# A change to a kernel

A Trainium2 kernel in raw Bass. Each change is traced through the code before it is run; then its result is given, and at the end why.

## The inputs

The reference program's inputs, by name, type and shape:

~~~text
x: float32 [2, 256, 512]
ctx_4096: float32 [2, 512, 512]
L0_attn_norm_w: float32 [512]
L0_attn_in_proj_w: float32 [18560, 512]
L0_attn_conv_w: float32 [10240, 4]
L0_attn_conv_b: float32 [10240]
L0_attn_dt_bias: float32 [128]
L0_attn_A_log: float32 [128]
L0_attn_Dp: float32 [128]
L0_attn_gnorm_w: float32 [8192]
L0_attn_out_proj_w: float32 [512, 8192]
L0_xattn_x1_scale: float32 [1]
L0_xattn_x1_zp: float32 [1]
L0_xattn_x2_scale: float32 [1]
L0_xattn_x2_zp: float32 [1]
L0_ffn_up: float32 [16, 32, 128]
L0_ffn_down: float32 [16, 128, 32]
L0_ffn_perm: int32 [512]
~~~

## The kernel

This version passes the check below. Parts that the changes do not touch are left out, as marked.

~~~python
from contextlib import ExitStack
import concourse.bass as bass
from concourse import mybir
F32 = mybir.dt.float32
F32R = mybir.dt.float32r
BF16 = mybir.dt.bfloat16
I32 = mybir.dt.int32
ALU = mybir.AluOpType
ACT = mybir.ActivationFunctionType
AX_X = mybir.AxisListType.X
P = 128
BATCH, SEQ, D = 2, 256, 512
TOK = BATCH * SEQ
TT = TOK // P
DK = D // P
GROUPS, HEADS, HD = 8, 128, 64
GH = HEADS // GROUPS
INNER = HEADS * HD
GC = INNER // GROUPS
CT = GC // P
NIN = 2 + 2 * CT
NCONV = 2 + CT
TAPS = 4
PAR = TAPS + 1
EPS = 1e-5
W_RING, RAW_RING = 6, 3
WO_RING, RAWO_RING = 4, 2
CTX = 512
FH, FD, FM = 16, 32, 128
MAGIC = 1.5 * 2.0 ** 23
def since(base, i, ring):
    return base + max(i + 1 - ring, 0)
def wait(eng, sem, value):
    if isinstance(value, int) and value <= 0:
        return
    eng.wait_ge(sem, value)
def decoder_layer(nc, x, ctx_in, w_in, w_dt, w_out, conv_par, norm_w, dt_bias, a_log, d_skip,
                  gnorm, quant, up, down, perm, perm_by_part, out):
    acs_dram = nc.dram_tensor("acs_parts", [3, HEADS, TOK], BF16, kind="Internal").ap()
    with ExitStack() as ctx:
        def sb(name, shape, dt=F32):
            return ctx.enter_context(nc.sbuf_tensor(name, shape, dt))
        def psum(name, shape):
            return ctx.enter_context(nc.psum_tensor(name, shape, F32))
        def sem(name):
            return ctx.enter_context(nc.semaphore(name))
# ... lines 47 to 51 left out
        w_lo = sb("w_lo", [P, W_RING, DK * P], F32R)
        rawo = sb("rawo", [P, RAWO_RING, D])
        wo_hi = sb("wo_hi", [P, WO_RING, D], F32R)
        wo_lo = sb("wo_lo", [P, WO_RING, D], F32R)
        hid = sb("hid", [P, CT, TOK])
        gate = sb("gate", [P, CT, TOK])
# ... lines 58 to 74 left out
        ident = sb("ident", [P, P])
        ones = sb("ones", [P, 1])
        convp = sb("convp", [P, GROUPS, NCONV * PAR])
        curc = sb("curc", [P, NCONV * PAR])
# ... lines 79 to 127 left out
        s_tf = sem("turn_free")
        s_rows = sem("rows_loaded")
        s_df = sem("diff_ready")
        s_cl = sem("diff_clamped")
        s_exp = sem("exp_done")
        s_ma = sem("decay_a_ready")
        s_mb = sem("decay_b_ready")
        s_y = sem("y_ready")
        s_z1 = sem("y_free")
        s_z = sem("z_done")
        s_zhi = sem("z_hi_done")
        s_zlo = sem("z_lo_done")
        s_sq = sem("square_done")
        s_sqs = sem("square_sum_done")
        s_ss = sem("token_sum_ready")
        s_ms = sem("mean_square_done")
        s_r = sem("rms_done")
        s_ou = sem("wo_used")
        s_oin = sem("out_in_ready")
        s_ofi = sem("out_added_in")
        s_of = sem("out_added")
        s_cur = sem("in_params")
        s_curs = sem("ssd_params")
        s_v = sem("vector_step")
        s_var = sem("variances")
        s_rst = sem("input_rstds")
        s_nt = sem("normed_tile")
        s_nT = sem("normed_turned")
        s_nhi = sem("normed_hi")
        s_nlo = sem("normed_lo")
        s_u = sem("layernormed")
        s_res = sem("residual_started")
        s_dt = sem("dt_projected")
        s_dtv = sem("dt_vector")
        s_dta = sem("dt_scalar")
        s_dtt = sem("dt_turned")
        s_dtT = sem("dt_kept")
        s_skip = sem("skip_spread")
        s_rows1 = sem("rows_of_ones")
        s_vt = sem("vector_tap")
        s_pa = sem("prologue_scalar")
        s_pp = sem("prologue_gpsimd")
        s_acs = sem("acs_stored")
        s_dtw = sem("dt_weights_split")
        s_perm = sem("perm_loaded")
        s_iota = sem("numbers_ready")
        s_ctx = [sem(f"context_loaded{c}") for c in range(BATCH * DK)]
        s_cs = sem("context_scaled")
        s_q2 = sem("context_quantised")
        s_ffw = sem("ffn_loaded")
        s_tp = sem("take_put_ready")
        s_uph = sem("up_hi_done")
        s_upl = sem("up_lo_done")
        s_cq = sem("q2_sums_ready")
        s_ev = sem("variance_ready")
        s_ep = sem("rstd_ready")
        s_aff = sem("quant_scales")
        s_x1 = sem("norm_scaled")
        s_q1 = sem("norm_quantised")
        s_q1t = sem("q1_turned")
        s_q1a = sem("q1T_kept_scalar")
        s_q1v = sem("q1T_kept_vector")
        s_rs = sem("q1_sums_ready")
        s_rq = sem("row_terms_ready")
        s_pr = sem("product_ready")
        s_px = sem("row_terms_added")
        s_f = sem("features")
        s_ft = sem("features_turned")
        s_fhi = sem("features_hi")
        s_flo = sem("features_lo")
        s_p = sem("features_permuted")
        s_phi = sem("permuted_hi")
        s_plo = sem("permuted_lo")
        s_up = sem("up_ready")
        s_gl = sem("gelu_done")
        s_dn = sem("down_ready")
        s_dlo = sem("down_split")
        s_fin = sem("ffn_ready")
        s_store = sem("out_tile_ready")
        s_out = sem("out_stored")
        v = hdt[:, 2:4, :].rearrange("p a (b n) -> p (a b) n", b=2)
        u = eA[:, :, :, :].rearrange("p a b n -> p (a b) n")
        sp_e, sp_w, dt_h, acs = (hid[:, i, :] for i in range(4, 8))
        sp_v, sp_a = gate[:, 4, :], gate[:, 5, :]
        sp_c, sp_l = (eB[:, i, :, :].rearrange("p a n -> p (a n)") for i in range(2))
        r1, r2, one_row, sp_r = z[:, 0, :], z[:, 1, :], sq[:, :], sqsum[:, :]
        parts = gate[:, 6:8, :].bitcast(BF16).rearrange("p a n -> p (a n)")[:, 0:3 * TOK].rearrange(
            "p (r n) -> p r n", r=3)
        wdt_raw = rawo[:, 0, :]
        dt_slot = WO_RING - 1
        ctx_raw = [raw[:, 0, :], raw[:, 1, :], raw[:, 2, :], th[:, 0, :], th[:, 1, :], gth[:, :], bc[:, 0, :],
                   bc[:, 1, :]]
        q2 = hid[:, 0:4, :].rearrange("p a n -> p (a n)").bitcast(BF16).rearrange("p (c n) -> p c n", c=BATCH * DK)
        e1 = hdt[:, 2:4, :].rearrange("p a (b n) -> p (a b) n", b=2)
        q1 = eA[:, 0, :, :].rearrange("p a n -> p (a n)").bitcast(BF16).rearrange("p (t d) -> p t d", t=TT)
        q1T = eA[:, 1, :, :].rearrange("p a n -> p (a n)").bitcast(BF16).rearrange("p (k n) -> p k n", k=DK)
        perm_row_i = rawo[:, 1, :].bitcast(I32)
        take = w_hi[:, 0:DK, :]
        put = w_lo[:, 0:DK, :]
        up_raw, up_hi, up_lo = (a[:, 0, :].rearrange("p (a m) -> p a m", a=DK) for a in (rawo, wo_hi, wo_lo))
        down_sb = rawo[:, 1, :].rearrange("p (h d) -> p h d", h=FH)
        f_hi, f_lo = h_hi, h_lo
        p_hi, p_lo = z_hi, z_lo
        free_hdt = hdt[:, 0:2, :].rearrange("p a (b n) -> p (a b) n", b=2)
        gel = [gate[:, i, :] for i in range(8)] + [hid[:, i, :] for i in range(4, 8)] + \
            [free_hdt[:, i, :] for i in range(4)]
        def out_bank(t):
            return ps_in[:, t - 2, :] if t >= 2 else ps_o[:, t, :]
        def feature_bank(k):
            return (ps_df[:, 0, :], ps_df[:, 1, :], ps_y[:, :], ps_t[:, :])[k]
        def permuted_bank(k):
            return (ps_in if k < 2 else ps_o)[:, k % 2, :]
        def df_bank(m, t, k):
            if isinstance(m, int) and m == last_m and t:
                return (ps_df[:, 0, :], ps_df[:, 1, :], ps_t[:, :])[k]
            return ps_df[:, (3 * t + k) % 2, :]
        def wide_bank(i):
            return permuted_bank(i % 4)
        def turned_bank(k):
            return (ps_df if k < 2 else ps_o)[:, k % 2, :]
        def first_tiles(n):
            if isinstance(n, int) and n < 2:
                return range(W_RING) if n == 0 else range(0)
            return range(4)
        def step_tiles(n, t):
            if isinstance(n, int) and n == 0:
                return range(W_RING + 2 * t, W_RING + 2 * t + 2)
            return range(4 + 2 * t, min(4 + 2 * t + 2, NIN))
        def out_tile_at(t):
            return {0: 2, 1: 3, 3: 4, 4: 5, 5: 6, 6: 7}.get(t)
        def diagonal(bank, k):
            return bank.rearrange("p (b i) -> p b i", b=BATCH)[:, :, 0:P] if k < 2 else bank
        def bank_in(n, i):
            if isinstance(n, int) and n == 0 and i % 4 >= 2:
                return ps_o[:, i % 2, :]
            return ps_in[:, i % 2, :]
        loops = GROUPS
        last_m = GROUPS - 1
        block = ctx.enter_context(nc.Block())
        @block.sync
        def _(sp):
            for t in range(TT):
                sp.dma_start(res[:, t, :], x[t * P:(t + 1) * P, :]).then_inc(s_x[t], 16)
            loads = [(nw[:, :], norm_w), (hcol[:, 0:1], dt_bias), (hcol[:, 1:2], a_log), (d2[:, :], d_skip),
                     (gn_in[:, :], gnorm), (convp[:, :, :], conv_par),
                     (qs[:, :], quant.partition_broadcast(P))]
            for dst, src in loads:
                sp.dma_start(dst, src).then_inc(s_par, 16)
            sp.dma_start(wdt_raw, w_dt).then_inc(s_wdt, 16)
            sp.dma_start(perm_row_i, perm.partition_broadcast(P)).then_inc(s_perm, 16)
            sp.dma_start(perm_col_i[:, :], perm_by_part).then_inc(s_perm, 16)
            def rows(g):
                for q in range(4):
                    src = acs_dram[:, bass.ds(g * GH + 4 * q, 4), :]
                    sp.dma_start(mov[32 * q:32 * q + 3, :, :], src).then_inc(s_rows, 16)
                    sp.dma_start(sta[32 * q + 3:32 * q + 6, :, :], src).then_inc(s_rows, 16)
            def load_in(n, i):
                wait(sp, s_lo, since(NIN * n, i, RAW_RING))
                sp.dma_start(raw[:, i % RAW_RING, :], w_in[bass.ds(n, 1), i, :, :]
                             .rearrange("a p c -> (a p) c")).then_inc(s_raw[i % RAW_RING], 16)
            def load_out(m, q):
                wait(sp, s_olo, since(CT * m, q, RAWO_RING))
                sp.dma_start(rawo[:, q % RAWO_RING, :], w_out[bass.ds(m, 1), q, :, :]
                             .rearrange("a p c -> (a p) c")).then_inc(s_rawo[q % RAWO_RING], 16)
            def iteration(n, do_in, do_ssd):
# ... lines 293 to 319 left out
            def load_context(blocks):
                for c in blocks:
                    sp.dma_start(ctx_raw[c], ctx_in[c // DK, (c % DK) * P:(c % DK + 1) * P, :])\
                      .then_inc(s_ctx[c], 16)
# ... lines 324 to 334 left out
            sp.wait_ge(s_olo, CT * GROUPS)
            sp.dma_start(up_raw, up).then_inc(s_ffw, 16)
            sp.dma_start(down_sb, down).then_inc(s_ffw, 16)
            for t in range(TT):
                sp.wait_ge(s_store, t + 1)
# ... lines 340 to 342 left out
        def _(pool):
# ... lines 344 to 365 left out
            def split_in(n, i):
                pool.wait_ge(s_hi, NIN * n + i + 1)
                wait(pool, s_in, since(NIN * n, i, W_RING))
                pool.tensor_tensor(w_lo[:, i % W_RING, :], raw[:, i % RAW_RING, :],
                                   w_hi[:, i % W_RING, :].bitcast(F32), ALU.subtract).then_inc(s_lo, 1)
            def split_out(m, q):
                pool.wait_ge(s_ohi, CT * m + q + 1)
                wait(pool, s_ou, since(CT * m, q, WO_RING))
                pool.tensor_tensor(wo_lo[:, q % WO_RING, :], rawo[:, q % RAWO_RING, :],
                                   wo_hi[:, q % WO_RING, :].bitcast(F32), ALU.subtract).then_inc(s_olo, 1)
            def decays_b(m, t):
                pool.wait_ge(s_exp, 3 * CT * m + 3 * t + 3)
                if t == 0:
                    pool.wait_ge(s_tf, (CT + 2) * (m + 1))
                b = eB[:, t % 2, :, :]
                pool.tensor_tensor(b, b, gmB[:, :, :].rearrange("p b i -> p (b i)").unsqueeze(1)
                                   .broadcast_to([P, 2, BATCH * P]), ALU.mult).then_inc(s_mb, 1)
            def add_square(m, t):
                pool.wait_ge(s_sq, CT * m + t + 1)
                if t > 1:
                    pool.wait_ge(s_sqs, (CT - 1) * m + t - 1)
                pool.tensor_tensor(sqsum[:, :], sqsum[:, :], sq[:, :], ALU.add).then_inc(s_sqs, 1)
            def group_rms(m):
                pool.wait_ge(s_ms, m + 1)
                pool.tensor_tensor(rgrp[:, :], ssum[:, :], half[:, 0, :], ALU.pow).then_inc(s_r, 1)
            def iteration(n, do_in, do_ssd):
                m = n - 1
                if do_in:
                    for i in first_tiles(n):
                        split_in(n, i)
                        if not do_ssd and i == 0:
                            pool.wait_ge(s_pa, 2)
                            pool.tensor_tensor(wo_lo[:, dt_slot, :], wdt_raw, wo_hi[:, dt_slot, :].bitcast(F32),
                                               ALU.subtract).then_inc(s_dtw, 1)
                for t in range(CT):
                    if do_ssd and t + 1 < CT:
                        decays_b(m, t + 1)
                    if do_in:
                        for i in step_tiles(n, t):
                            split_in(n, i)
                    if not do_ssd and t >= CT - TT:
                        k = t - (CT - TT)
                        pool.wait_ge(s_u, k + 1)
                        pool.tensor_tensor(res[:, k, :], res[:, k, :], u[:, k, :], ALU.add)\
                            .then_inc(s_res, 1)
                    if do_ssd:
                        if t:
                            add_square(m, t)
                        if t >= 4:
                            split_out(m, t - 4)
                if do_ssd:
                    split_out(m, 4)
                    split_out(m, 5)
                    group_rms(m)
                    split_out(m, 6)
                    split_out(m, 7)
                if do_in:
                    decays_b(n, 0)
            iteration(0, True, False)
            iteration(1, True, True)
            with pool.Fori(2, loops) as n:
                iteration(n, True, True)
            for q in range(2):
                split_out(last_m, q)
            for t in range(CT):
                if t + 1 < CT:
                    decays_b(last_m, t + 1)
                if t:
                    add_square(last_m, t)
                if out_tile_at(t):
                    split_out(last_m, out_tile_at(t))
            group_rms(last_m)
            pool.wait_ge(s_uph, 1)
            pool.tensor_tensor(up_lo, up_raw, up_hi.bitcast(F32), ALU.subtract).then_inc(s_upl, 1)
            for k in range(2):
                pool.wait_ge(s_ev, k + 1)
                pool.tensor_tensor(rstd[:, :], rstd[:, :], half[:, 0, :], ALU.pow).then_inc(s_ep, 1)
        @block.scalar
        def _(act):
            def cast_in(n, i):
                act.wait_ge(s_raw[i % RAW_RING], (NIN // RAW_RING * 16) * n + 16 * (i // RAW_RING + 1))
                wait(act, s_in, since(NIN * n, i, W_RING))
                act.activation(w_hi[:, i % W_RING, :], raw[:, i % RAW_RING, :], ACT.Copy).then_inc(s_hi, 1)
            def cast_out(m, q):
                act.wait_ge(s_rawo[q % RAWO_RING], (CT // RAWO_RING * 16) * m + 16 * (q // RAWO_RING + 1))
                wait(act, s_ou, since(CT * m, q, WO_RING))
                act.activation(wo_hi[:, q % WO_RING, :], rawo[:, q % RAWO_RING, :], ACT.Copy).then_inc(s_ohi, 1)
            def conv_dst(c):
                return bc[:, c, :] if c < 2 else hid[:, c - 2, :]
            def tap0(n, c, do_ssd):
                i = c if c < 2 else 2 * c - 1
                act.wait_ge(s_in, NIN * n + i + 1)
                if c == 0:
                    act.wait_ge(s_cur, 2 * n + 1)
                if c < 2:
                    wait(act, s_t, (CT + 2) * n)
                elif do_ssd:
                    act.wait_ge(s_z1, CT * (n - 1) + c - 1)
                act.activation(conv_dst(c), bank_in(n, i), ACT.Identity, scale=curc[:, c * PAR + 3:c * PAR + 4],
                               bias=curc[:, c * PAR + 4:c * PAR + 5]).then_inc(s_tap0, 1)
            def conv_tanh(n, c):
                act.wait_ge(s_taps, NCONV * n + c + 1)
                wait(act, s_conv, since(NCONV * n, c, 2))
                act.activation(th[:, c % 2, :], conv_dst(c), ACT.Tanh, scale=0.5).then_inc(s_cth, 1)
            def gate_tanh(n, t):
                act.wait_ge(s_in, NIN * n + 3 + 2 * t)
                wait(act, s_gate, CT * n + t)
                act.activation(gth[:, :], bank_in(n, 2 + 2 * t), ACT.Tanh, scale=0.5).then_inc(s_gth, 1)
            def exps(m, t, banks):
                for k in banks:
                    act.wait_ge(s_df, 3 * CT * m + 3 * t + k + 1)
                    blocks = diagonal(df_bank(m, t, k), k)
                    act.activation(blocks, blocks, ACT.Relu).then_inc(s_cl, 1)
                for k in banks:
                    act.wait_ge(s_cl, 3 * CT * m + 3 * t + k + 1)
                    if k == 0:
                        if isinstance(m, int) and m == 0 and t == 0:
                            act.wait_ge(s_res, TT)
                        wait(act, s_y, since(CT * m, t, 2))
                    dst = eA[:, t % 2, k, :] if k < 2 else eB[:, t % 2, :, :].rearrange("p a n -> p (a n)")
                    act.activation(dst, df_bank(m, t, k), ACT.Exp, scale=-1.0).then_inc(s_exp, 1)
            def z_high_and_square(m, t):
                act.wait_ge(s_z, CT * m + t + 1)
                wait(act, s_ou, CT * m)
                act.activation(z_hi[:, t, :], z[:, t % 2, :], ACT.Copy,
                               scale=curs[:, CT + t:CT + t + 1]).then_inc(s_zhi, 1)
                if t == 0:
                    wait(act, s_ss, m)
                else:
                    wait(act, s_sqs, (CT - 1) * m + t - 1)
                act.activation(sqsum[:, :] if t == 0 else sq[:, :], z[:, t % 2, :],
                               ACT.Square).then_inc(s_sq, 1)
# ... lines 498 to 529 left out
                            gate_tanh(n, t)
                        for i in step_tiles(n, t):
                            cast_in(n, i)
                    if do_ssd and t >= 4:
                        cast_out(m, t - 4)
                if do_in:
                    tap0(n, CT + 1, do_ssd)
                    conv_tanh(n, CT + 1)
                if do_ssd:
                    cast_out(m, 4)
                    cast_out(m, 5)
                if do_in:
                    exps(n, 0, (0, 1))
                if do_ssd:
                    cast_out(m, 6)
                    cast_out(m, 7)
                if do_in:
                    exps(n, 0, (2,))
            def dt_exp():
                act.wait_ge(s_dtv, 1)
                act.activation(sp_e, sp_a, ACT.Exp, scale=-1.0).then_inc(s_dta, 1)
            def dt_log():
                act.wait_ge(s_dtv, 2)
                act.activation(sp_l, sp_w, ACT.Ln).then_inc(s_dta, 1)
                act.preload_act_table(ACT.Exp)
                act.wait_ge(s_dta, 2)
                act.activation(sp_r, sp_l, ACT.Exp, scale=-1.0).then_inc(s_dta, 1)
            act.wait_ge(s_par, 16 * 7)
            act.activation(hcol[:, 2:3], hcol[:, 1:2], ACT.Exp).then_inc(s_pa, 1)
            cast_in(0, 0)
            act.wait_ge(s_nT, TT)
            for k in range(DK):
                act.activation(h_hi[:, k, :], turned_bank(k), ACT.Copy, scale=nw[:, k:k + 1]).then_inc(s_nhi, 1)
            act.wait_ge(s_wdt, 16)
            act.activation(wo_hi[:, dt_slot, :], wdt_raw, ACT.Copy).then_inc(s_pa, 1)
            cast_in(0, 1)
            iteration(0, True, False)
            iteration(1, True, True)
            with act.Fori(2, loops) as n:
                iteration(n, True, True)
            cast_out(last_m, 0)
            cast_out(last_m, 1)
            for t in range(CT):
                if t + 1 < CT:
                    exps(last_m, t + 1, (0, 1, 2))
                z_high_and_square(last_m, t)
                if out_tile_at(t):
                    cast_out(last_m, out_tile_at(t))
                act.wait_ge(s_ctx[t], 16)
                act.activation(ctx_raw[t], ctx_raw[t], ACT.Identity, scale=qd[:, 1:2], bias=qs[:, 3:4])\
                   .then_inc(s_cs, 1)
            act.wait_ge(s_ffw, 32)
            act.wait_ge(s_ou, CT * GROUPS)
            act.activation(up_hi, up_raw, ACT.Copy).then_inc(s_uph, 1)
            act.preload_act_table(ACT.Gelu)
            act.wait_ge(s_aff, 1)
            for t in range(TT):
                act.activation(e1[:, t, :], res[:, t, :], ACT.Identity, scale=qa[:, t:t + 1],
                               bias=qb[:, t:t + 1]).then_inc(s_x1, 1)
            act.wait_ge(s_q1t, 1)
            act.activation(q1T[:, 0:2, :].rearrange("p a n -> p (a n)"), ps_y[:, :].bitcast(BF16), ACT.Copy)\
               .then_inc(s_q1a, 1)
            act.wait_ge(s_rq, 1)
            for t in range(TT):
                act.activation(res[:, t, :], res[:, t, :], ACT.Identity, bias=rowq[:, t:t + 1]).then_inc(s_px, 1)
            act.wait_ge(s_ft, 1)
            for k in range(DK):
                act.activation(f_hi[:, k, :], feature_bank(k), ACT.Copy).then_inc(s_fhi, 1)
            for k in range(DK):
                act.wait_ge(s_p, k + 1)
                act.activation(p_hi[:, k, :], permuted_bank(k), ACT.Copy).then_inc(s_phi, 1)
            for h in range(FH):
                act.wait_ge(s_up, h + 1)
                act.activation(gel[h], wide_bank(h), ACT.Gelu).then_inc(s_gl, 1)
        @block.vector
        def _(dve):
            chain = [0]
            def step(ins):
                chain[0] += 1
                ins.then_inc(s_v, 1)
                dve.wait_ge(s_v, chain[0])
            for t in range(TT):
                dve.wait_ge(s_x[t], 16)
                dve.bn_stats(stats[:, t, :], res[:, t, :]).then_inc(s_v, 1)
            for t in range(TT):
                dve.wait_ge(s_v, t + 1)
                dve.bn_aggr(mv[:, t, :], stats[:, t, :]).then_inc(s_v, 1)
            chain[0] = 2 * TT
            dve.wait_ge(s_v, 2 * TT)
            dve.tensor_scalar(rstds[:, 0, :], mv[:, :, 1], EPS, None, ALU.add).then_inc(s_var, 1)
            dve.wait_ge(s_var, 1)
            dve.scalar_tensor_tensor(rstds[:, 1, :], rstds[:, 0, :], EPS, mv[:, :, 1], ALU.mult, ALU.add)\
               .then_inc(s_var, 1)
            dve.wait_ge(s_rst, 1)
            for t in range(TT):
                dve.tensor_scalar(v[:, t, :], res[:, t, :], mv[:, t, 0:1], rstds[:, 1, t:t + 1],
                                  ALU.subtract, ALU.mult).then_inc(s_nt, 1)
            dve.memset(ones[:, :], 1.0)
            dve.memset(ones_b[:, :], 1.0)
            dve.wait_ge(s_pp, 5)
            dve.tensor_copy(ident_b[:, :], ident[:, :])
            dve.memset(one_row, 1.0)
            dve.wait_ge(s_par, 16 * 7)
            for k in range(DK):
                dve.wait_ge(s_nhi, k + 1)
                dve.scalar_tensor_tensor(h_lo[:, k, :], turned_bank(k), nw[:, k:k + 1],
                                         h_hi[:, k, :].bitcast(F32), ALU.mult, ALU.subtract).then_inc(s_nlo, 1)
            def dt_abs():
                dve.wait_ge(s_dt, 1)
                step(dve.tensor_scalar(sp_v, ps_y[:, :], hcol[:, 0:1], None, ALU.add))
                dve.scalar_tensor_tensor(sp_a, sp_v, -1.0, sp_v, ALU.mult, ALU.max).then_inc(s_dtv, 1)
            def dt_w():
                dve.wait_ge(s_dta, 1)
                dve.tensor_scalar(sp_w, sp_e, 1.0, None, ALU.add).then_inc(s_dtv, 1)
                dve.wait_ge(s_dtv, 2)
                step(dve.tensor_scalar(sp_a, sp_w, -1.0, None, ALU.add))
                step(dve.tensor_tensor(sp_c, sp_e, sp_a, ALU.subtract))
            def dt_sum():
                dve.wait_ge(s_dta, 3)
                step(dve.tensor_tensor(sp_c, sp_c, sp_r, ALU.mult))
                step(dve.tensor_tensor(sp_c, sp_c, sp_l, ALU.add))
                dve.scalar_tensor_tensor(dt_h, sp_v, 0.0, sp_c, ALU.max, ALU.add).then_inc(s_dtv, 1)
                dve.wait_ge(s_dtv, 3)
                step(dve.tensor_scalar(r1, dt_h, hcol[:, 2:3], -1.0, ALU.mult, ALU.mult))
            def dt_keep():
                dve.wait_ge(s_dtt, 1)
                dve.tensor_scalar(dtT[:, :, :], ps_t[:, :].rearrange("p (c h) -> p c h", c=TT), 0.5, None,
                                  ALU.mult).then_inc(s_dtT, 1)
                dve.wait_ge(s_dtT, 1)
                dve.tensor_copy(dtg[:, :, :], dtT[:, :, 0:GH]).then_inc(s_cur, 1)
                dve.wait_ge(s_cur, 2)
            def running_sums():
                for b in range(BATCH):
                    seq = slice(b * SEQ, (b + 1) * SEQ)
                    step(dve.tensor_tensor_scan(acs[:, seq], one_row[:, seq], r1[:, seq], 0.0, ALU.mult, ALU.add))
                step(dve.tensor_copy(parts[:, 0, :], acs))
            def other_parts():
                step(dve.tensor_tensor(r1, acs, parts[:, 0, :], ALU.subtract))
                step(dve.tensor_copy(parts[:, 1, :], r1))
                step(dve.tensor_tensor(r2, r1, parts[:, 1, :], ALU.subtract))
                dve.tensor_copy(parts[:, 2, :], r2).then_inc(s_dtv, 1)
            def layernormed():
                for t in range(TT):
                    dve.tensor_scalar(u[:, t, :], res[:, t, :], mv[:, t, 0:1], rstds[:, 0, t:t + 1],
                                      ALU.subtract, ALU.mult).then_inc(s_u, 1)
                for k in range(2):
                    step(dve.reciprocal(qd[:, k:k + 1], qs[:, 2 * k:2 * k + 1]))
# ... lines 677 to 690 left out
            def conv_dst(c):
                return bc[:, c, :] if c < 2 else hid[:, c - 2, :]
# ... lines 693 to 705 left out
            def conv_silu(n, c):
                dve.wait_ge(s_cth, NCONV * n + c + 1)
                dve.scalar_tensor_tensor(conv_dst(c), th[:, c % 2, :], 1.0, conv_dst(c), ALU.add, ALU.mult)\
                   .then_inc(s_conv, 1)
            def gated(n, t):
                dve.wait_ge(s_gth, CT * n + t + 1)
                if isinstance(n, int) and n == 0 and t == 6:
                    dve.wait_ge(s_acs, 16)
                dve.scalar_tensor_tensor(gate[:, t, :], gth[:, :], 1.0, bank_in(n, 2 + 2 * t), ALU.add, ALU.mult)\
                   .then_inc(s_gate, 1)
            def turned(n, t):
                dve.wait_ge(s_t, (CT + 2) * n + t + 1)
                dve.tensor_tensor(
                    hdt[:, :, t * P:(t + 1) * P].rearrange("p c (h q) -> p c h q", h=2),
                    ps_t[:, :].rearrange("p (c h q) -> p c h q", c=TT, h=2),
                    dtg[:, :, 2 * t:2 * t + 2].unsqueeze(3).broadcast_to([P, TT, 2, HD]),
                    ALU.mult).then_inc(s_tf, 1)
            def scores(n):
                dve.wait_ge(s_t, (CT + 2) * n + CT + 1)
                src = ps_t[:, :].rearrange("p (b i) -> p b i", b=BATCH)
                dve.tensor_tensor(gmA[:, :, 0:P], src[:, :, 0:P], keep[:, :].unsqueeze(1).broadcast_to([P, BATCH, P]),
                                  ALU.mult)
                dve.tensor_scalar(gmA[:, :, P:SEQ], src[:, :, P:SEQ], 0.25, None, ALU.mult).then_inc(s_tf, 1)
                dve.wait_ge(s_t, (CT + 2) * n + CT + 2)
                dve.tensor_tensor(gmB[:, :, :], ps_t[:, 0:BATCH * P].rearrange("p (b i) -> p b i", b=BATCH),
                                  keep[:, :].unsqueeze(1).broadcast_to([P, BATCH, P]), ALU.mult).then_inc(s_tf, 1)
            def decays_a(m, t):
                dve.wait_ge(s_exp, 3 * CT * m + 3 * t + 2)
                if t == 0:
                    dve.wait_ge(s_tf, (CT + 2) * (m + 1))
                a = eA[:, t % 2, :, :]
                dve.tensor_tensor(a, a, gmA[:, :, :].rearrange("p b i -> p (b i)").unsqueeze(1)
                                  .broadcast_to([P, 2, TOK]), ALU.mult).then_inc(s_ma, 1)
            def ssd_params(m):
                wait(dve, s_zhi, CT * m)
                dve.tensor_copy(curs[:, :], skipgn[:, bass.ds(m, 1), :].rearrange("p a c -> p (a c)"))\
                   .then_inc(s_curs, 1)
            def skip_and_gate(m, t):
                dve.wait_ge(s_y, CT * m + t + 1)
                wait(dve, s_sq, since(CT * m, t, 2))
                dve.scalar_tensor_tensor(z[:, t % 2, :], hid[:, t, :], curs[:, t:t + 1], ps_y[:, :],
                                         ALU.mult, ALU.add).then_inc(s_z1, 1)
                dve.wait_ge(s_z1, CT * m + t + 1)
                dve.tensor_tensor(z[:, t % 2, :], z[:, t % 2, :], gate[:, t, :], ALU.mult).then_inc(s_z, 1)
            def z_low(m, t):
                dve.wait_ge(s_zhi, CT * m + t + 1)
                wait(dve, s_ou, CT * m)
                dve.scalar_tensor_tensor(z_lo[:, t, :], z[:, t % 2, :], curs[:, CT + t:CT + t + 1],
                                         z_hi[:, t, :].bitcast(F32), ALU.mult, ALU.subtract).then_inc(s_zlo, 1)
            def mean_square(m):
                dve.wait_ge(s_ss, m + 1)
                dve.tensor_scalar(ssum[:, :], ps_y[:, 0:TT], 1.0 / (4 * GC), EPS, ALU.mult, ALU.add)\
                   .then_inc(s_ms, 1)
            def add_output(t):
                dve.scalar_tensor_tensor(res[:, t, :], out_bank(t), rgrp[:, t:t + 1], res[:, t, :],
                                         ALU.mult, ALU.add).then_inc(s_ofi if t >= 2 else s_of, 1)
            def iteration(n, do_in, do_ssd):
# ... lines 763 to 814 left out
                if do_ssd:
                    dve.wait_ge(s_r, m + 1)
                    dve.wait_ge(s_oin, m + 1)
                    for t in (2, 3, 0, 1):
                        if t == 0:
                            dve.wait_ge(s_ou, CT * (m + 1))
                        add_output(t)
            iteration(0, True, False)
# ... lines 823 to 825 left out
            def round_context(c):
                dve.wait_ge(s_cs, c + 1)
                step(dve.tensor_scalar(ctx_raw[c], ctx_raw[c], 0.0, 255.0, ALU.max, ALU.min))
                dve.tensor_scalar(q2[:, c, :], ctx_raw[c], MAGIC, -(MAGIC + 128.0), ALU.add, ALU.add)\
                   .then_inc(s_q2, 1)
            def one_hot(k):
                dve.tensor_scalar(take[:, k, :], perm_row[:, :], dcol[:, k:k + 1], None, ALU.is_equal)\
                   .then_inc(s_tp, 1)
                dve.tensor_scalar(put[:, k, :], iota_row[:, :], perm_col[:, k:k + 1], None, ALU.is_equal)\
                   .then_inc(s_tp, 1)
# ... lines 836 to 847 left out
            def variance_of_all():
                dve.wait_ge(s_v, chain[0])
                for t in range(TT):
                    dve.bn_aggr(mv[:, t, :], stats[:, t, :]).then_inc(s_v, 1)
                chain[0] += TT
                dve.wait_ge(s_v, chain[0])
                dve.tensor_scalar(rstd[:, :], mv[:, :, 1], EPS, None, ALU.add).then_inc(s_ev, 1)
            def statistics(t):
                dve.bn_stats(stats[:, t, :], res[:, t, :]).then_inc(s_v, 1)
                chain[0] += 1
            dve.wait_ge(s_r, GROUPS)
            for pair, ready in (((2, 3), (s_oin, GROUPS)), ((0, 1), (s_ou, CT * GROUPS))):
                dve.wait_ge(*ready)
                for t in pair:
# ... lines 862 to 884 left out
            dve.wait_ge(s_rs, 1)
            dve.tensor_scalar(rowq[:, :], ps_y[:, 0:TT], qd[:, 6:7], qd[:, 7:8], ALU.subtract, ALU.mult)\
               .then_inc(s_rq, 1)
            for t in range(TT):
# ... lines 889 to 895 left out
            for t in range(TT):
                dve.tensor_scalar(e1[:, t, :], res[:, t, :], mv[:, t, 0:1], rstd[:, t:t + 1],
                                  ALU.subtract, ALU.mult).then_inc(s_f, 1)
            for k in range(DK):
                dve.wait_ge(s_fhi, k + 1)
                dve.tensor_tensor(f_lo[:, k, :], feature_bank(k), f_hi[:, k, :].bitcast(F32), ALU.subtract)\
                   .then_inc(s_flo, 1)
            for k in range(DK):
                dve.wait_ge(s_phi, k + 1)
                dve.tensor_tensor(p_lo[:, k, :], permuted_bank(k), p_hi[:, k, :].bitcast(F32), ALU.subtract)\
                   .then_inc(s_plo, 1)
            for k in range(DK):
                dve.wait_ge(s_dn, k + 1)
                src = feature_bank(k)
                step(dve.tensor_copy(f_hi[:, k, :], src))
                dve.tensor_tensor(f_lo[:, k, :], src, f_hi[:, k, :].bitcast(F32), ALU.subtract).then_inc(s_dlo, 1)
            for t in range(TT):
                dve.wait_ge(s_fin, t + 1)
                dve.tensor_tensor(res[:, t, :], res[:, t, :], wide_bank(t), ALU.add).then_inc(s_store, 1)
        @block.tensor
        def _(pe):
            def split3(dst, lhs, rhs, first, last):
                (lh, ll), (rh, rl) = lhs, rhs
                pe.matmul(dst, lh, rh, start=first, stop=False)
                pe.matmul(dst, lh, rl, start=False, stop=False)
                return pe.matmul(dst, ll, rh, start=False, stop=last)
# ... lines 922 to 928 left out
            def dt_product():
                pe.wait_ge(s_dtw, 1)
                for k in range(DK):
                    cols = slice(k * P, (k + 1) * P)
                    last = split3(ps_y[:, :], (wo_hi[:, dt_slot, cols], wo_lo[:, dt_slot, cols]),
                                  (h_hi[:, k, :], h_lo[:, k, :]), k == 0, k == DK - 1)
                last.then_inc(s_dt, 1)
                pe.wait_ge(s_par, 16 * 7)
                pe.matmul(ps_df[:, 0, 0:GROUPS * CT], sel[:, :], d2[:, :], start=True, stop=True).then_inc(s_skip, 1)
            def dt_turn():
                pe.wait_ge(s_dtv, 3)
                for t in range(TT):
                    last = pe.transpose(ps_t[:, t * P:(t + 1) * P], dt_h[:, t * P:(t + 1) * P], ident[:, :])
                last.then_inc(s_dtt, 1)
            def project(n, i, do_ssd):
# ... lines 944 to 956 left out
                for k in range(DK):
                    if not do_ssd and i == 0:
                        pe.wait_ge(s_nlo, k + 1)
                    cols = slice(k * P, (k + 1) * P)
                    last = split3(bank_in(n, i), (w_hi[:, i % W_RING, cols], w_lo[:, i % W_RING, cols]),
                                  (h_hi[:, k, :], h_lo[:, k, :]), k == 0, k == DK - 1)
                last.then_inc(s_in, 1)
            def turn(n, t):
                pe.wait_ge(s_conv, NCONV * n + t + 3)
                if isinstance(n, int) and n == 0 and t == 0:
                    pe.wait_ge(s_dtT, 1)
                wait(pe, s_tf, (CT + 2) * n + t)
                for c in range(TT):
                    last = pe.transpose(ps_t[:, c * P:(c + 1) * P], hid[:, t, c * P:(c + 1) * P], ident[:, :])
                last.then_inc(s_t, 1)
            def scores_a(n):
                pe.wait_ge(s_tf, (CT + 2) * n + CT)
                for b in range(BATCH):
                    at = b * SEQ
                    last = pe.matmul(ps_t[:, at:at + SEQ], bc[:, 0, at:at + P], bc[:, 1, at:at + SEQ],
                                     start=True, stop=True)
                last.then_inc(s_t, 1)
            def scores_b(n):
                pe.wait_ge(s_tf, (CT + 2) * n + CT + 1)
                for b in range(BATCH):
                    at = b * SEQ + P
                    last = pe.matmul(ps_t[:, b * P:(b + 1) * P], bc[:, 0, at:at + P], bc[:, 1, at:at + P],
                                     start=True, stop=True)
                last.then_inc(s_t, 1)
            def diffs(m, t, banks):
                if t == 0:
                    pe.wait_ge(s_rows, 16 * 8 * (m + 1))
                for k in banks:
# ... lines 990 to 995 left out
                    for hh in heads:
                        h = 2 * t + hh
                        q = slice(32 * (h // 4), 32 * (h // 4) + 6)
                        for b in range(BATCH):
                            at = b * SEQ if k < 2 else b * SEQ + P
# ... lines 1001 to 1005 left out
            def outputs(m, t):
# ... lines 1007 to 1011 left out
                for b in range(BATCH):
                    at = b * SEQ
                    for half_seq in range(2):
                        for hh in range(2):
                            rows_ = slice(HD * hh, HD * (hh + 1))
                            w = hdt[:, 2 * b + half_seq, t * P + HD * hh:t * P + HD * (hh + 1)]
                            if half_seq == 0:
# ... lines 1019 to 1025 left out
            def token_sums(m):
                pe.wait_ge(s_sqs, (CT - 1) * (m + 1))
                pe.wait_ge(s_z1, CT * (m + 1))
                for t in range(TT):
                    last = pe.matmul(ps_y[:, t:t + 1], sqsum[:, t * P:(t + 1) * P], ones[:, :],
                                     start=True, stop=True)
                last.then_inc(s_ss, 1)
            def out_pair(m, j, do_in):
# ... lines 1034 to 1038 left out
                for pair in ((2, 3), (0, 1)) if last_pair else ((0, 1), (2, 3)):
# ... lines 1040 to 1042 left out
                    for k in (2 * j, 2 * j + 1):
                        for t in pair:
                            dst = out_bank(t)
                            cols = slice(t * P, (t + 1) * P)
                            last = split3(dst, (z_hi[:, k, cols], z_lo[:, k, cols]),
                                          (wo_hi[:, k % WO_RING, :], wo_lo[:, k % WO_RING, :]), k == 0, k == CT - 1)
                        if last_pair and pair == (2, 3):
                            if k == CT - 1:
                                last.then_inc(s_oin, 1)
                        elif last_pair or pair == (2, 3):
                            last.then_inc(s_ou, 1)
            def iteration(n, do_in, do_ssd):
                m = n - 1
# ... lines 1056 to 1100 left out
            def out_tile(k):
# ... lines 1102 to 1105 left out
                for t in (0, 1, 2, 3) if k < CT - 1 else (2, 3, 0, 1):
                    cols = slice(t * P, (t + 1) * P)
                    last = split3(out_bank(t), (z_hi[:, k, cols], z_lo[:, k, cols]),
                                  (wo_hi[:, k % WO_RING, :], wo_lo[:, k % WO_RING, :]), k == 0, k == CT - 1)
                    if k == CT - 1 and t == 3:
                        last.then_inc(s_oin, 1)
                        token_sums(last_m)
                last.then_inc(s_ou, 1)
            for t in range(CT):
                if t + 1 < CT:
# ... lines 1116 to 1127 left out
            last.then_inc(s_cq, 1)
            pe.wait_ge(s_ms, GROUPS)
            pe.wait_ge(s_tf, (CT + 2) * GROUPS)
            for t in range(TT):
                pe.wait_ge(s_q1, t + 1)
                for k in range(DK):
                    bank = (ps_t if k >= 2 else ps_y)[:, :].bitcast(BF16)
                    at = (k % 2) * TOK + t * P
                    last = pe.transpose(bank[:, at:at + P], q1[:, t, k * P:(k + 1) * P], ident_b[:, :])
            last.then_inc(s_q1t, 1)
            def product(t, ks):
                for k in ks:
                    last = pe.matmul(out_bank(t), q1T[:, k, t * P:(t + 1) * P], q2[:, (t // 2) * DK + k, :],
                                     start=(k == 0), stop=(k == DK - 1), skip_group_check=True)
                return last
            pe.wait_ge(s_q1a, 1)
            pe.wait_ge(s_of, 2 * GROUPS)
            pe.wait_ge(s_ofi, 2 * GROUPS)
            for t in range(TT):
                product(t, (0, 1))
            pe.wait_ge(s_q1v, 1)
            for t in range(TT):
                for k in range(DK):
                    last = pe.matmul(ps_y[:, t:t + 1], q1T[:, k, t * P:(t + 1) * P], ones_b[:, 0:1],
                                     start=(k == 0), stop=(k == DK - 1))
            last.then_inc(s_rs, 1)
            for t in range(TT):
                product(t, (2, 3)).then_inc(s_pr, 1)
            for t in range(TT):
                pe.wait_ge(s_f, t + 1)
                for k in range(DK):
                    last = pe.transpose(feature_bank(k)[:, t * P:(t + 1) * P], e1[:, t, k * P:(k + 1) * P],
                                        ident[:, :])
            last.then_inc(s_ft, 1)
            pe.wait_ge(s_tp, 2 * DK)
            for d in range(DK):
                pe.wait_ge(s_flo, d + 1)
                for k in range(DK):
                    for part in (f_hi, f_lo):
                        last = pe.matmul(permuted_bank(k), take[:, d, k * P:(k + 1) * P], part[:, d, :],
                                         start=(d == 0 and part is f_hi), stop=(d == DK - 1 and part is f_lo),
                                         skip_group_check=True)
                    if d == DK - 1:
                        last.then_inc(s_p, 1)
            def up_product(h):
                if h < 4:
                    pe.wait_ge(s_plo, h + 1)
                else:
                    pe.wait_ge(s_gl, h - 3)
                if h >= 4 and h % 4 == 0:
                    pe.wait_ge(s_plo, h // 4 + 1)
                r = slice(FD * (h % 4), FD * (h % 4) + FD)
                split3(wide_bank(h), (up_hi[r, h // 4, :], up_lo[r, h // 4, :]),
                       (p_hi[r, h // 4, :], p_lo[r, h // 4, :]), True, True).then_inc(s_up, 1)
            def down_product(k):
                pe.wait_ge(s_gl, 4 * k + 4)
                for h in range(4 * k, 4 * k + 4):
                    last = pe.matmul(feature_bank(k)[FD * (h % 4):FD * (h % 4) + FD, :], down_sb[:, h, :],
                                     gel[h], start=True, stop=True, skip_group_check=True)
                last.then_inc(s_dn, 1)
            def put_back(k, t):
                pe.wait_ge(s_dlo, k + 1)
                for part in (f_hi, f_lo):
                    last = pe.matmul(wide_bank(t), part[:, k, t * P:(t + 1) * P], put[:, k, :],
                                     start=(k == 0 and part is f_hi), stop=(k == DK - 1 and part is f_lo),
                                     skip_group_check=True)
                if k == DK - 1:
                    last.then_inc(s_fin, 1)
            pe.wait_ge(s_upl, 1)
            for h in range(FH):
                up_product(h)
            for k in range(DK):
                down_product(k)
            for k in range(DK):
                for t in range(TT):
                    put_back(k, t)
_INS = ["x", "ctx", "w_in", "w_dt", "w_out", "conv_par", "norm_w", "dt_bias", "a_log", "d_skip", "gnorm",
        "quant", "up", "down", "perm", "perm_by_part"]
def lay_out(np, i):
    w = np.asarray(i["L0_attn_in_proj_w"])
    bcn = GROUPS * P
    def tiles(rows):
        r = rows.reshape(-1, P, DK, P)
        return r.transpose(0, 3, 2, 1)
    gate_t = tiles(w[:INNER]).reshape(GROUPS, CT, P, DK, P)
    hid_t = tiles(w[INNER:2 * INNER]).reshape(GROUPS, CT, P, DK, P)
    b_t = tiles(w[2 * INNER:2 * INNER + bcn]).reshape(GROUPS, 1, P, DK, P)
    c_t = tiles(w[2 * INNER + bcn:2 * INNER + 2 * bcn]).reshape(GROUPS, 1, P, DK, P)
    by_turns = np.stack([gate_t, hid_t], axis=2).reshape(GROUPS, 2 * CT, P, DK, P)
    w_in = np.concatenate([b_t, c_t, by_turns], axis=1).reshape(GROUPS, NIN, P, DK * P)
    w_dt = tiles(w[2 * INNER + 2 * bcn:]).reshape(P, DK * P)
    w_out = np.asarray(i["L0_attn_out_proj_w"]).T.reshape(GROUPS, CT, P, D)
    par = np.concatenate([np.asarray(i["L0_attn_conv_w"]), np.asarray(i["L0_attn_conv_b"])[:, None]], axis=1)
    hp = par[:INNER].reshape(GROUPS, CT, P, PAR)
    bp = par[INNER:INNER + bcn].reshape(GROUPS, 1, P, PAR)
    cp = par[INNER + bcn:].reshape(GROUPS, 1, P, PAR)
    conv_par = np.concatenate([bp, cp, hp], axis=1).transpose(2, 0, 1, 3).reshape(P, GROUPS, NCONV * PAR)
    quant = np.concatenate([np.asarray(i["L0_xattn_" + n]) for n in ("x1_scale", "x1_zp", "x2_scale", "x2_zp")])
    return {
        "x": np.asarray(i["x"]).reshape(TOK, D),
        "ctx": np.asarray(i["ctx_4096"]),
        "w_in": w_in, "w_dt": w_dt, "w_out": w_out, "conv_par": conv_par,
        "norm_w": np.asarray(i["L0_attn_norm_w"]).reshape(DK, P).T,
        "dt_bias": np.asarray(i["L0_attn_dt_bias"]).reshape(HEADS, 1),
        "a_log": np.asarray(i["L0_attn_A_log"]).reshape(HEADS, 1),
        "d_skip": np.asarray(i["L0_attn_Dp"]).reshape(GROUPS * CT, 2).T,
        "gnorm": np.asarray(i["L0_attn_gnorm_w"]).reshape(GROUPS * CT, P).T,
        "quant": quant,
        "up": np.asarray(i["L0_ffn_up"]).reshape(DK, P, FM).transpose(1, 0, 2),
        "down": np.asarray(i["L0_ffn_down"]).transpose(1, 0, 2),
        "perm": np.asarray(i["L0_ffn_perm"]),
        "perm_by_part": np.asarray(i["L0_ffn_perm"]).reshape(DK, P).T,
    }
def kernel(**inputs):
    import numpy as np
    import concourse.bacc as bacc
    from concourse.bass_utils import run_bass_kernel_spmd
    nc = bacc.Bacc("TRN2", target_bir_lowering=False, num_devices=1)
    laid = lay_out(np, inputs)
    arrays, args = {}, []
    for name in _INS:
        a = np.ascontiguousarray(laid[name])
        arrays[f"in_{name}"] = a
        args.append(nc.dram_tensor(f"in_{name}", a.shape, mybir.dt.from_np(a.dtype), kind="ExternalInput").ap())
    args.append(nc.dram_tensor("out_x", (TOK, D), F32, kind="ExternalOutput").ap())
# ... lines 1253 to 1256 left out
~~~

## The check

Each version is built for the chip and then run in the instruction-level simulator with its race detector on. The run must end, and the outputs must be finite and agree with the reference within bounds. A version can fail by a data race, a semaphore race, a deadlock, NaN or inf, wrong values, a read of memory that it has not written, or a refusal by the build. The simulator fills memory that was never written with NaN and refuses most reads of bytes that still belong to an earlier tile.

## Change 1, to the kernel above

~~~diff
--- before.py
+++ after.py
@@ -176,6 +176,7 @@
         s_q2 = sem("context_quantised")
         s_ffw = sem("ffn_loaded")
         s_tp = sem("take_put_ready")
+        s_upz = sem("up_zeroed")
         s_uph = sem("up_hi_done")
         s_upl = sem("up_lo_done")
         s_cq = sem("q2_sums_ready")
@@ -224,7 +225,8 @@
         perm_row_i = rawo[:, 1, :].bitcast(I32)
         take = w_hi[:, 0:DK, :]
         put = w_lo[:, 0:DK, :]
-        up_raw, up_hi, up_lo = (a[:, 0, :].rearrange("p (a m) -> p a m", a=DK) for a in (rawo, wo_hi, wo_lo))
+        up_raw = rawo[:, 0, :].rearrange("p (a m) -> p a m", a=DK)
+        up_hi, up_lo = (a[:, :, :].rearrange("p k (j m) -> p k j m", j=4) for a in (wo_hi, wo_lo))
         down_sb = rawo[:, 1, :].rearrange("p (h d) -> p h d", h=FH)
         f_hi, f_lo = h_hi, h_lo
         p_hi, p_lo = z_hi, z_lo
@@ -435,9 +437,13 @@
                 if out_tile_at(t):
                     split_out(last_m, out_tile_at(t))
             group_rms(last_m)
-            pool.wait_ge(s_uph, 1)
-            pool.tensor_tensor(up_lo, up_raw, up_hi.bitcast(F32), ALU.subtract).then_inc(s_upl, 1)
             for k in range(2):
+                if k == 1:
+                    for j in range(4):
+                        r = slice(FD * j, FD * (j + 1))
+                        pool.wait_ge(s_uph, j + 1)
+                        pool.tensor_tensor(up_lo[r, :, j, :], up_raw[r, :, :], up_hi[r, :, j, :].bitcast(F32),
+                                           ALU.subtract).then_inc(s_upl, 1)
                 pool.wait_ge(s_ev, k + 1)
                 pool.tensor_tensor(rstd[:, :], rstd[:, :], half[:, 0, :], ALU.pow).then_inc(s_ep, 1)
         @block.scalar
@@ -578,9 +584,6 @@
                 act.wait_ge(s_ctx[t], 16)
                 act.activation(ctx_raw[t], ctx_raw[t], ACT.Identity, scale=qd[:, 1:2], bias=qs[:, 3:4])\
                    .then_inc(s_cs, 1)
-            act.wait_ge(s_ffw, 32)
-            act.wait_ge(s_ou, CT * GROUPS)
-            act.activation(up_hi, up_raw, ACT.Copy).then_inc(s_uph, 1)
             act.preload_act_table(ACT.Gelu)
             act.wait_ge(s_aff, 1)
             for t in range(TT):
@@ -589,6 +592,15 @@
             act.wait_ge(s_q1t, 1)
             act.activation(q1T[:, 0:2, :].rearrange("p a n -> p (a n)"), ps_y[:, :].bitcast(BF16), ACT.Copy)\
                .then_inc(s_q1a, 1)
+            act.wait_ge(s_ffw, 32)
+            act.wait_ge(s_ou, CT * GROUPS)
+            for w in (wo_hi, wo_lo):
+                act.activation(w[:, :, :].rearrange("p a n -> p (a n)"), ones[:, :].broadcast_to([P, WO_RING * D]),
+                               ACT.Copy, scale=0.0).then_inc(s_upz, 1)
+            act.wait_ge(s_upz, 2)
+            for j in range(4):
+                r = slice(FD * j, FD * (j + 1))
+                act.activation(up_hi[r, :, j, :], up_raw[r, :, :], ACT.Copy).then_inc(s_uph, 1)
             act.wait_ge(s_rq, 1)
             for t in range(TT):
                 act.activation(res[:, t, :], res[:, t, :], ACT.Identity, bias=rowq[:, t:t + 1]).then_inc(s_px, 1)
@@ -1176,9 +1188,9 @@
                     pe.wait_ge(s_gl, h - 3)
                 if h >= 4 and h % 4 == 0:
                     pe.wait_ge(s_plo, h // 4 + 1)
-                r = slice(FD * (h % 4), FD * (h % 4) + FD)
-                split3(wide_bank(h), (up_hi[r, h // 4, :], up_lo[r, h // 4, :]),
-                       (p_hi[r, h // 4, :], p_lo[r, h // 4, :]), True, True).then_inc(s_up, 1)
+                k, j = h // 4, h % 4
+                split3(wide_bank(h), (up_hi[:, k, j, :], up_lo[:, k, j, :]), (p_hi[:, k, :], p_lo[:, k, :]),
+                       True, True).then_inc(s_up, 1)
             def down_product(k):
                 pe.wait_ge(s_gl, 4 * k + 4)
                 for h in range(4 * k, 4 * k + 4):
@@ -1193,7 +1205,7 @@
                                      skip_group_check=True)
                 if k == DK - 1:
                     last.then_inc(s_fin, 1)
-            pe.wait_ge(s_upl, 1)
+            pe.wait_ge(s_upl, 4)
             for h in range(FH):
                 up_product(h)
             for k in range(DK):
~~~

### Trace

1. Hunks in order.
- Adds semaphore `s_upz`.
- `up_raw` stays `rawo[:, 0, :]` as [128, 4, 128]. `up_hi` and `up_lo` grow from slot 0 to all four slots of `wo_hi` and `wo_lo`, shape [128, k=4, j=4, m=128].
- GpSimd: the single subtract becomes four 32-partition subtracts, placed between the two `pow` trips; `s_uph` waits 1..4, `s_upl` counts to 4.
- ScalarE: the `s_ffw`/`s_ou` waits and the `up_hi` copy are removed before `preload_act_table`.
- ScalarE: the same waits return after the `q1T` copy, followed by two zero fills of `wo_hi` and `wo_lo` (`s_upz`) and four 32-partition copies (`s_uph`).
- TensorE `up_product`: full 128-partition operands, indices `k, j`.
- TensorE: the `s_upl` wait goes from 1 to 4.

2. Shapes and values. `wo_hi` is [128, WO_RING=4, D=512]; `(j m)` with j=4 gives m=128=FM. `up_hi[r, :, j, :]` is [32, 4, 128], as is `up_raw[r, :, :]`. For h=0: k=0, j=0, the stationary operand holds `up_raw[0:32, 0, :]` in rows 0..31 and zero elsewhere. For h=6: k=1, j=2, rows 64..95 of slot 1, columns 256..383. For h=15: k=3, j=3, rows 96..127. The old form contracted `up_hi[r, h // 4, :]` with `p_hi[r, h // 4, :]`; the new one adds 96 rows of zero times `p_hi[:, k, :]`. Those rows are written over all 128 partitions by `act.activation(p_hi[:, k, :], permuted_bank(k), ACT.Copy)` and are finite, so the sums are unchanged.

3. Is the zero fill really zero? The Trainium skill, ScalarE: Activation LUTs, states that an activation computes func(scale·in + bias); with `scale=0.0` the result is 0 if the input is finite. The input is `ones`, written by `dve.memset(ones[:, :], 1.0)`. That memset has no increment of its own. Later VectorE instructions, such as the `h_lo` ops, increment `s_nlo`, which TensorE waits for in `project`; TensorE much later increments `s_q1t`, and `act.wait_ge(s_q1t, 1)` stands before the fill. The VectorE queue is strict FIFO, and hundreds of VectorE instructions lie between. `token_sums` reads `ones` through the same kind of chain. The read is of written, finite data.

4. Does the fill overwrite slots that are still in use? All four slots are now written.
- TensorE readers: `act.wait_ge(s_ou, CT * GROUPS)` waits for 64. `out_tile` ends with `last.then_inc(s_ou, 1)` on a matmul, and matmuls complete in program order (the Trainium skill, PSUM — Partial Sum Buffer), so all out-projection reads of every slot are complete, as is the far earlier `dt_product` read of slot 3.
- GpSimd `split_out` reads `wo_hi` and writes `wo_lo`. The waits of `out_tile` on `s_olo` are left out. The printed chain closes it: SP does `sp.wait_ge(s_olo, CT * GROUPS)` before both loads that increment `s_ffw`, and ScalarE waits `s_ffw >= 32`. All 64 splits have completed by then.
- ScalarE's own `cast_out` writes of `wo_hi`: each increments `s_ohi`, `split_out` waits for it, so the same chain covers them.
No other alias uses `wo_hi` or `wo_lo`: `take` and `put` live in `w_hi` and `w_lo`, `down_sb` in `rawo[:, 1, :]`.

5. Fill against the block copies on the same engine. Both fills increment `s_upz`; `act.wait_ge(s_upz, 2)` is the total, met only by both. The four copies write partitions 0..31, 32..63, 64..95, 96..127, which are disjoint from each other. They read `up_raw` after `s_ffw >= 32`, the full count of two DMAs.

6. GpSimd subtracts. Trip j waits `s_uph >= j + 1`. Only ScalarE increments `s_uph`, four times in FIFO order, so value j+1 names copy j. Copy j follows `s_upz >= 2`, so the fill of `wo_lo` precedes the write of `up_lo[r, :, j, :]`. The read of `up_raw` is ordered through ScalarE's `s_ffw` wait. The four subtracts touch disjoint partitions and none reads what another GpSimd instruction of this group wrote, so the warning about Q7 cores not forming a barrier does not bite. The neighbouring `pow` ops work on `rstd` and `half`, other buffers.

7. TensorE. `pe.wait_ge(s_upl, 4)` is the total of the four increments, so all of `up_lo`, and through `s_uph` and `s_upz` all of `up_hi`, is complete. Each matmul now reads all 128 partitions of `p_hi[:, k, :]` and `p_lo[:, k, :]`. h=0..3 need k=0: waits `s_plo >= 1..4`. By h=3 the wait is 4, covering every k. `s_plo` follows `s_phi`, so `p_hi` is covered. The destination `wide_bank(h)` is `permuted_bank(h % 4)`; its readers are finished at `s_plo >= h + 1` for h<4, and at `s_gl >= h - 3` after. Each `split3` opens with `start=True` on a whole bank of 512 columns.

8. Deadlock? New order on GpSimd: `pow` 0 (needs `s_ev >= 1`), subtracts (need `s_uph`), `pow` 1. New order on ScalarE: `s_aff`, `e1` ops, `s_q1t`, fill, copies, `s_rq`. `s_aff` depends on `s_ep >= 1`, from `pow` 0, which now waits on nothing from `s_uph`. So ScalarE reaches the copies. `pow` 1 needs the copies; the copies need `s_q1t`, `s_ffw` and `s_ou`. TensorE increments `s_q1t` after `s_q1`, `s_ms`, `s_tf`, all from the first normalisation, before the `product` whose result feeds the second variance. `s_ffw` needs `s_olo >= 64`, which GpSimd gives before `group_rms(last_m)`. No cycle forms. The VectorE lines that wait on `s_ep` are left out.

9. Waits removed from the earlier place: `s_ffw >= 32` and `s_ou >= 64` no longer precede the `e1` activations and the `q1T` copy. `e1` aliases `hdt[:, 2:4, :]`, read by `outputs`; the activations also read `res`. `s_aff` comes from VectorE after it passes `dve.wait_ge(s_ou, CT * GROUPS)` in the printed pair loop and takes statistics of `res`; the increment line itself is left out, but `qa` and `qb` derive from those statistics. `q1T` in `eA` follows `s_q1t`, a late TensorE increment. `down_sb` for `down_product` is ordered by `s_gl`, after ScalarE's `s_ffw` wait.

10. Legality. Start partitions 0, 32, 64, 96 are equal for all operands of each instruction. Writers of the float32r buffers write them as float32r views. The fill has 2048 elements per partition, under the 64K free limit in SBUF. The step-0 broadcast input on ScalarE is new; the Trainium skill does not say whether the build restricts it, nor `scale=0.0` with Copy, though Copy with a scale is used for `h_hi`. One more semaphore joins about a hundred printed ones against the 256 on the core, of which some are reserved; the left-out declarations prevent a total. No SBUF growth.

11. Weighing. No race, stale read or cycle follows from the printed lines, and the values match by step 2. The riskiest new access is the fill of all four slots of `wo_hi` and `wo_lo`, closed by `act.wait_ge(s_ffw, 32)` and `act.wait_ge(s_ou, CT * GROUPS)`. The remaining risks are a build refusal of the broadcast fill and the unsignalled `ones` memset. The forecast is a pass.

Verdict before the run: it passes the check (chance of passing: 80 in 100).

### Result

The version failed with a data race.

~~~text
RaceCondition: Serialization hazard (Pool instruction with Q7 core 0 reading SBUF partitions 32-47 then Pool instruction with Q7 core 2 reading SBUF partitions 32-47): the earlier instruction is Pool instruction #362 and engine Pool is only synchronized with Pool instructions through #360 when the current instruction issues; two Q7 cores both reading, or both writing, the same 16 SBUF partitions at the same time can corrupt data and hang the Pool engine (seen on trn2 hardware). Make the Pool engine wait for the earlier instruction's completion before it issues the current one.
Earlier instruction:
I-937 :  PL TensorTensor wait:S[up_hi_done]>=2 out=[dt.float32r@wo_lo_set+65664:[[2048, 32], [512, 4], [1, 128]]] in=[dt.float32@rawo_set+32768:[[1024, 32], [1, 512]], dt.float32@wo_hi_set+65664:[[2048, 32], [512, 4], [1, 128]]] op=AluOpType.subtract  update:S[up_lo_done]++1
Current instruction:
I-943 :  PL TensorTensor wait:S[variance_ready]>=2 out=[dt.float32@rstd_set:[[4, 128], [1, 4]]] in=[dt.float32@rstd_set:[[4, 128], [1, 4]], dt.float32@half_set:[[8, 128], [1, 4]]] op=AluOpType.pow  update:S[rstd_ready]++1
~~~

## Trying a fix

The message pairs the `up_lo` subtract of j=1, Pool #362, with the second `pow` into `rstd`; Pool is synchronized only through #360. The subtract's operands start at partition 32. Q7 cores are counted from that start, so core 0 reads 32-47. The 128-partition `pow` starts at 0, so core 2 reads 32-47. Between them stand the subtracts of j=2 and j=3 with their `s_uph` waits, and `pool.wait_ge(s_ev, k + 1)`; the chains of these waits do not include `s_upl`. Different buffers do not help: the clash is over partitions. The change set it off by placing subtracts on `r` before `pow` 1. Slices j=2 and j=3 clash likewise. Pool has to wait for their completion before issuing `pow` 1; one wait on all four `s_upl` increments supplies that and keeps the split.

~~~diff
--- before.py
+++ after.py
@@ -445,4 +445,5 @@
                         pool.tensor_tensor(up_lo[r, :, j, :], up_raw[r, :, :], up_hi[r, :, j, :].bitcast(F32),
                                            ALU.subtract).then_inc(s_upl, 1)
+                    pool.wait_ge(s_upl, 4)
                 pool.wait_ge(s_ev, k + 1)
                 pool.tensor_tensor(rstd[:, :], rstd[:, :], half[:, 0, :], ALU.pow).then_inc(s_ep, 1)
~~~

The count 4 is the total of `s_upl`, so all four subtracts have completed when `pow` 1 issues. Among themselves they use cores 0 and 1 on disjoint partitions, and `pow` 0 is already behind them through `s_ep`, `s_aff` and `s_uph`. No subtract waits on `pow` 1, so no cycle forms. The remaining risk is a fault further on, in the full-height `up_product`, which the stopped run may have hidden; its waits look complete. Chance of passing: 90 in 100.

The patched version passed the check.

The run confirms that the check accepts the order and the full-height `up_product`; the patched version was not run on a chip. The patch cures the fault: the Pool engine waits for all four subtracts to complete. It gives up only their overlap with the second `pow`. The forecast's link from `pow` 0 through `s_ep` to `s_aff` guesses at left-out lines, though the first message's #360 agrees with it.

## Why change 1 failed

The deciding rule comes from the message: two Q7 cores must not both read, or both write, the same 16 partitions at once, whatever the tensors. Before the change nothing beyond queue order was needed here: the single subtract spanned all 128 partitions from 0, like the `pow`, so each core met only its own partitions.

The message reports that the overlap can corrupt data and hang the engine, as seen on trn2.

The trace in hindsight. Step 6 reached the pair and dismissed it: "The neighbouring `pow` ops work on `rstd` and `half`, other buffers." It assumed that consecutive Pool instructions conflict only through shared bytes, and it never asked which cores run a 32-partition instruction starting at 32, 64 or 96.

The printed code showed the novelty: `r = slice(FD * j, FD * (j + 1))` gives the only printed Pool instructions that start above partition 0. No Pool wait in the failing version's printed lines names `s_upl`; step 7 checked that semaphore for TensorE only.

Step 11's "No race" is false, and it ranked the fill as riskiest, which the patched version keeps unchanged. Step 10's "about a hundred printed" semaphores are 87 by the printed declarations before the change, with `s_ctx` counted as eight. Step 8's "all from the first normalisation" is wrong for two of its three semaphores: `s_ms` is counted by `mean_square` and `s_tf` by `turned` and `scores`, once or more per group; its conclusion that no cycle forms stands. The trace named no second fault.

To carry over. When a change gives a GpSimd instruction a partition range that starts above partition 0, look for GpSimd instructions before and after it that read, or write, the same partitions as it does from a different start. For each such pair, check that the engine waits, directly or through a chain of semaphores, for the earlier one to complete before it issues the later one. Different tensors do not close the question.
